# A change to a kernel

A Trainium2 kernel in raw Bass. Each change is traced through the code before it is run; then its result is given, and at the end why.

## The inputs

From the reference program:

~~~python
kernel_name = 'mk_recurrent_d1_jaxref_r4_b4a310'
~~~

The reference program's inputs, by name, type and shape:

~~~text
L0_attn_x: float32 [8, 512, 512]
L0_attn_Wq: float32 [512, 512]
L0_attn_Wk: float32 [512, 512]
L0_attn_Wv: float32 [512, 512]
L0_attn_Wo: float32 [512, 512]
L0_ffn_w_fc: float32 [2048, 512]
L0_ffn_w_proj: float32 [512, 2048]
~~~

## The kernel

This version passes the check below. Parts that the changes do not touch are left out, as marked.

~~~python
from contextlib import ExitStack
import concourse.bass as bass
from concourse import mybir
F32 = mybir.dt.float32
F16 = mybir.dt.float16
BF16 = mybir.dt.bfloat16
ALU = mybir.AluOpType
ACT = mybir.ActivationFunctionType
AX_X = mybir.AxisListType.X
RMAX = bass.bass_isa.ReduceOp.max
RADD = bass.bass_isa.ReduceOp.add
P = 128
NB, S, D = 8, 512, 512
H, DK = 16, 32
NF = DK // 2
F = 4 * D
NT = S // P
ND = D // P
FC = F // P
HS = P // NF
GH = P // DK
NG = H // GH
KS = 3 * DK
KM = KS + 2
ROPE_SHRINK = 1.0 / 16
LN_EPS, BIT_EPS = 1e-5, 1e-6
MASKED = -1e30
KEY_COLS = [0, 512, 1024, 896]
PROBS = 1280
PER_ROUND = {3: 2, 2: 2, 1: 4, 0: 8}
ROUNDS = [(i, h, PER_ROUND[i]) for i in (3, 2, 1, 0) for h in range(0, H, PER_ROUND[i])]
# ... lines 32 to 37 stand in the diff
        def sb(name, shape, dt):
            return ctx.enter_context(nc.sbuf_tensor(name, shape, dt))
        def sem(name):
            return ctx.enter_context(nc.semaphore(name))
        qkT = sb("qkT", [P, 2, 2, ND, 2, 2, P], F16)
        voT = sb("voT", [P, 2, 2, ND, D], F16)
        fcT = sb("fcT", [P, ND, F], F16)
        projT = sb("projT", [P, FC, D], F16)
        stacks = sb("stacks", [P, 2, H, S], F16)
        q_stack, k_stack = stacks[:, 0], stacks[:, 1]
        arena = sb("arena", [P, 2, GH, PROBS], F32)
        probs = arena[:]
        arena_f = arena[:].rearrange("p a b c -> p (a b c)")
        hid = arena_f[:, 0:8192].bitcast(F16).rearrange("p (s f t) -> p s f t", s=2, f=FC)
        rope_prods = arena_f[:, 8192:10240].rearrange("p (k t) -> p k t", k=4)
        result = rope_prods
        xr_buf = sb("xr_buf", [P, NT, D], F32)
        x_sb = xr_buf[:]
        rope_sum = xr_buf[:].rearrange("p (a b) t -> p a b t", a=2)
        xh_buf = sb("xh_buf", [P, NT, D], F32)
        xhat = xh_buf[:]
        gelu_out = xh_buf[:, 0:2, :]
        hid_f32 = xh_buf[:, 2:4, :]
        xT = sb("xT", [P, 2, ND, S], F16)
# ... lines 62 to 68 stand in the diff
        maxT = mix[0:2 * H, 1, 0:S // 2].bitcast(F16)
        split_buf = sb("split_buf", [P, 2, 4, S], F16)
        split_f = split_buf[:].rearrange("p a b t -> p (a b t)").bitcast(F32)
        squares = split_f[:, 0:1024].rearrange("p (a t) -> p a t", a=2)
# ... lines 73 to 75 left out
        c_diag = split_f[:, 1536:2048].rearrange("p (t n) -> p t n", t=NT)
        first_c_diag = mix[:, 1, :].rearrange("p (t n) -> p t n", t=NT)
        v_sb = sb("v_sb", [P, NT, D], F32)
        ctxT = sb("ctxT", [P, 2, NG, S], F16)
        gate = sb("gate", [P, NT, D], F32)
        resid = sb("resid", [P, 2, D], F32)
        w_rowsum = sb("w_rowsum", [P, D], F16)
        ident16 = sb("ident16", [P, P], F16)
# ... lines 84 to 90 stand in the diff
        ln = sb("ln", [P, 8, NT], F32)
        norm_c = sb("norm_c", [P, NT], F32)
        minus_half = sb("minus_half", [P, NT], F32)
        ffn = sb("ffn", [P, 12, NT], F32)
        gate_scale = sb("gate_scale", [P, 2, NT], F32)
        w_part = ffn[:].rearrange("p k t -> p (k t)")[:, 0:8]
        w_all = sb("w_all", [P, 6], F32)
        scl = sb("scl", [P, 20], F32)
        raw_attn = [gate[:], ctxT[:].rearrange("p a b t -> p (a b t)").bitcast(F32).rearrange("p (a t) -> p a t", a=ND),
                    v_sb[:], rope_prods]
        raw_fc = arena_f[:, 0:8192].rearrange("p (c d) -> p c d", c=FC)
# ... lines 102 to 104 left out
        below = gate[:].rearrange("p a t -> p (a t)").bitcast(F16).rearrange("p (a t) -> p a t", a=8)
        magnitudes = ctxT[:].rearrange("p a b t -> p (a b t)").bitcast(F32)
        banks = ctx.enter_context(nc.psum_tensor("banks", [P, 8, 512], F32))
        banks16 = banks[:].rearrange("p b c -> p (b c)").bitcast(F16).rearrange("p (b c) -> p b c", b=8)
        TURN_BANKS = (6, 7, 0, 1)
        st_region = [banks[:, 0:3, :].rearrange("p b c -> p (b c)"), banks[:, 3:6, :].rearrange("p b c -> p (b c)")]
        w_dma = [sem(f"w_dma{i}") for i in range(6)]
        tab_dma, ones_dma = sem("tab_dma"), sem("ones_dma")
        stood_alone = sem("stood_alone")
        consts = sem("consts")
        w_max_ready, w_max_all = sem("w_max_ready"), sem("w_max_all")
        w_abs_part, w_abs_ready, w_abs_all = sem("w_abs_part"), sem("w_abs_ready"), sem("w_abs_all")
        attn_scl_step, ffn_scl_step = sem("attn_scl_step"), sem("ffn_scl_step")
        w_hi_ready, w_unit_ready = sem("w_hi_ready"), sem("w_unit_ready")
        w_below_pool, w_below_dve = sem("w_below_pool"), sem("w_below_dve")
        w_turned, w_kept = sem("w_turned"), sem("w_kept")
        thresholds = sem("thresholds")
        rowsum_ps, rowsum_kept = sem("rowsum_ps"), sem("rowsum_kept")
        x_dma, out_dma, max_dma = sem("x_dma"), sem("out_dma"), sem("max_dma")
        resid_dma = [sem("resid_dma0"), sem("resid_dma1")]
        stack_dma = [sem("stack_dma0"), sem("stack_dma1")]
        bn_ready, mv_ready, ln_step = sem("bn_ready"), sem("mv_ready"), sem("ln_step")
        xhat_ready, diag_ready = sem("xhat_ready"), sem("diag_ready")
        xT_ps, xhi_ready, xlo_ready = sem("xT_ps"), sem("xhi_ready"), sem("xlo_ready")
        c_ps, rope_row_ready = sem("c_ps"), sem("rope_row_ready")
        qk_ps, rope_prod_ready, rope_sum_ready = sem("qk_ps"), sem("rope_prod_ready"), sem("rope_sum_ready")
        rot_hi_ready, rot_lo_ready = sem("rot_hi_ready"), sem("rot_lo_ready")
        v_ps, v_ready = sem("v_ps"), sem("v_ready")
        wo_ps, scaled_ready, result_ready = sem("wo_ps"), sem("scaled_ready"), sem("result_ready")
        fc_ps, gelu_ready, hid_ready = sem("fc_ps"), sem("gelu_ready"), sem("hid_ready")
        hid_hi_ready, hid_lo_ready = sem("hid_hi_ready"), sem("hid_lo_ready")
        sq_ready, sq_added, sq_ps = sem("sq_ready"), sem("sq_added"), sem("sq_ps")
        down_ps, down_kept = sem("down_ps"), sem("down_kept")
        s_ps, max_ready, max_hi, max_lo = sem("s_ps"), sem("max_ready"), sem("max_hi"), sem("max_lo")
        maxT_ps, maxT_ready = sem("maxT_ps"), sem("maxT_ready")
# ... lines 140 to 146 stand in the diff
        G_FC, G_PROJ, INV_G, THR, MTHR, BIT_EPS_G, HALF_GP = 10, 11, 12, 13, 15, 17, 18
        def col(c):
            return scl[:, c:c + 1]
        units = [("attn", m, o) for m in range(3) for o in range(ND)]
        n_first = len(units)
        units += [("fc", o) for o in range(0, FC, 2)]
# ... lines 153 to 161 left out
        def alone(eng):
            eng.sem_inc(stood_alone, 1)
        @block.sync
        def _(sp):
# ... lines 166 to 169 left out
            sp.dma_start(x_sb, x[0].rearrange("(t p) d -> p t d", p=P)).then_inc(x_dma, 16)
# ... lines 171 to 185 left out
            def body(b, first=False, last=False):
# ... lines 187 to 189 left out
                else:
                    sp.wait_ge(w_kept, n_units)
                    sp.dma_start(k_stack[KS:KM, :, :], ones16[:]).then_inc(ones_dma, 16)
                for pair in range(4):
                    stack, heads = (q_stack, k_stack)[pair // 2], slice(HS * (pair % 2), HS * (pair % 2 + 1))
                    if pair == 0 and not first:
                        sp.wait_ge(st_ps, b * H)
                    sp.wait_ge(rot_lo_ready, b * 8 + 2 * pair + 2)
                    order = ((0, 0, 1), (0, 1, 0))[pair // 2]
                    for third, part in enumerate(order):
                        for half in range(2):
                            row = third * DK + half * NF
                            sp.dma_start(stack[row:row + NF, heads, :], split_buf[:, pair % 2, 2 * part + half, :]
                                         ).then_inc(stack_dma[pair % 2], 16)
                if not last:
                    sp.dma_start(x_sb, x[b + 1].rearrange("(t p) d -> p t d", p=P)).then_inc(x_dma, 16)
# ... lines 206 to 208 left out
                sp.dma_start(q_stack[KS:KM, :, :], maxT[:, :]).then_inc(max_dma, 16)
            body(0, first=True)
            with sp.Fori(1, NB - 1) as b:
                body(b)
            body(NB - 1, last=True)
            load_resid(NB - 1, 0)
            load_resid(NB - 1, 1)
            store_result(NB - 1)
            sp.wait_ge(out_dma, NB * NT * 16)
        @block.tensor
        def _(pe):
            pe.wait_ge(consts, 1)
            def turn_weights(first, end):
                for u in range(first, end):
# ... lines 223 to 225 left out
                    for k in range(8):
                        mm = pe.transpose(banks16[:, TURN_BANKS[u % 4], k * P:(k + 1) * P],
                                          ring[:, u % 4, k // 4, (k % 4) * P:(k % 4 + 1) * P], ident16[:])
                    mm.then_inc(w_turned, 1)
            def ternary_row_sums():
                pe.wait_ge(w_kept, n_units)
                for f in range(FC):
                    mm = pe.matmul(banks[:, 6, :], ones16[:], projT[:, f, :], start=(f == 0), stop=(f == FC - 1))
                mm.then_inc(rowsum_ps, 1)
            def three_products(out_ap, hi_lo, n, key):
                for c in range(n):
                    for k, (a, r) in enumerate(((0, 0), (0, 1), (1, 0))):
                        lhs, rhs = hi_lo(a, r, c)
                        mm = pe.matmul(out_ap, lhs, rhs, start=(c == 0 and k == 0), stop=(c == n - 1 and k == 2))
                return mm
            def out_projection(b):
                for t in range(NT):
                    if t == 0:
                        pe.wait_ge(ctx_lo, b * NG + NG)
                    if t >= 2:
                        pe.wait_ge(scaled_ready, b * NT + t - 1)
                    three_products(banks[:, 6 + t % 2, :],
                                   lambda a, r, c: (ctxT[:, a, c, t * P:(t + 1) * P], voT[:, 1, r, c, :]),
                                   NG, "o").then_inc(wo_ps, 1)
            def turn_tokens(b, t, first=False):
                if t == 0 and not first:
                    pe.wait_ge(probs_ready, b * H - 1)
                if t == 3 and not first:
                    pe.wait_ge(probs_ready, b * H)
                pe.wait_ge(xhat_ready, b * NT + t + 1)
                for c in range(ND):
                    mm = pe.transpose(banks[:, X_BANKS[t], c * P:(c + 1) * P], xhat[:, t, c * P:(c + 1) * P], ident32[:])
                mm.then_inc(xT_ps, 1)
            def spread_norms(b, first=False):
                if first:
                    pe.wait_ge(w_kept, n_first)
                pe.wait_ge(diag_ready, b * NT + NT)
                for t in range(NT):
                    mm = pe.matmul(banks[:, 1, t * P:(t + 1) * P], ones32[:],
                                   (first_c_diag if first else c_diag)[:, t, :], start=True, stop=True)
                mm.then_inc(c_ps, 1)
            def body(b, first=False, last=False):
                for t in range(NT):
# ... lines 269 to 273 left out
                    three_products(banks[:, t % 2, :],
                                   lambda a, r, c: (xT[:, a, c, t * P:(t + 1) * P], voT[:, 0, r, c, :]),
                                   ND, "v").then_inc(v_ps, 1)
                for pair in range(4):
                    if pair == 2 and first:
# ... lines 279 to 281 left out
                    if pair >= 2:
                        pe.wait_ge(rope_prod_ready, b * 16 + 4 * (pair - 2) + 4)
                    for half in range(2):
                        three_products(banks[:, 2 + 2 * (pair % 2) + half, :],
                                       lambda a, r, c: (qkT[:, pair // 2, r, c, pair % 2, half, :], xT[:, a, c, :]),
# ... lines 287 to 289 left out
                for f in range(FC):
                    if f < 2:
                        pe.wait_ge(v_ready, b * NT + 3 + f)
                    else:
                        pe.wait_ge(gelu_ready, b * FC + f - 1)
                    for c in range(ND):
                        for part in range(2):
                            mm = pe.matmul(banks[:, f % 2, :], fcT[:, c, f * P:(f + 1) * P], xT[:, part, c, :],
                                           start=(c == 0 and part == 0), stop=(c == ND - 1 and part == 1))
                    mm.then_inc(fc_ps, 1)
                def down():
                    for t in range(NT):
                        if t == 0:
                            if first:
                                pe.wait_ge(rowsum_kept, 1)
                            else:
# ... lines 306 to 323 stand in the diff
                    if r == 0:
                        for s in stack_dma:
                            pe.wait_ge(s, (b + 1) * 192)
                        pe.wait_ge(rope_prod_ready, b * 16 + 16)
# ... lines 328 to 331 left out
                    for k in range(n):
                        bank, at = 2 + 2 * (r % 2) + k // per_bank, (k % per_bank) * keys
                        pe.matmul(banks[:, bank, at:at + keys], q_stack[0:KS, h0 + k, i * P:(i + 1) * P],
                                  k_stack[0:KS, h0 + k, 0:keys], start=True, stop=False)
                        mm = pe.matmul(banks[:, bank, at + i * P:at + keys], ident_bf[:], mask_q[:], start=False, stop=True)
                    mm.then_inc(s_ps, 1)
                    while given < DOWN_BESIDE_SCORES * (r + 1) // NR:
                        next(downs)
                        given += 1
                pe.wait_ge(max_lo, b + 1)
                for i in range(NT):
                    mm = pe.transpose(banks16[0:2 * H, 1, i * P:(i + 1) * P],
                                      max_parts[:, i].rearrange("p s h -> p (s h)"), ident16[:])
                mm.then_inc(maxT_ps, 1)
# ... lines 346 to 357 stand in the diff
                    if h == 0:
                        pe.wait_ge(max_dma, (b + 1) * 16)
                    if h == 1:
                        pe.wait_ge(sums_read, b + 1)
                    if h >= 2:
                        pe.wait_ge(probs_ready, b * H + h - 1)
# ... lines 364 to 378 stand in the diff
                    for bank in (6, 7):
                        for k in range(GH):
                            head = GH * g + k
                            lhs = v_sb[:, j, head * DK:(head + 1) * DK] if bank == 6 else ones32[:, 0:DK]
                            mm = pe.matmul(banks[k * DK:(k + 1) * DK, bank, j * P:S], lhs, probs[:, g % 2, k, at:at + n],
                                           start=(j == 0), stop=(j == NT - 1), tile_position=(0, k * DK))
                    if j == NT - 1:
                        mm.then_inc(pv_ps, 1)
                for g in range(NG + 1):
# ... lines 388 to 393 stand in the diff
                            if k == 0:
                                for t in range(3):
                                    turn_tokens(b + 1, t)
# ... lines 397 to 406 left out
            with pe.Fori(1, NB - 1) as b:
                body(b)
            body(NB - 1, last=True)
            out_projection(NB - 1)
        @block.scalar
        def _(act):
            def keep_weights(u):
# ... lines 414 to 416 left out
                if unit[0] == "fc":
                    dst = fcT[:, :, unit[1] * P:(unit[1] + 2) * P].rearrange("p c (o n) -> p o c n", o=2)
                    mm = nc.scalar.copy(dst, src.rearrange("p (o c n) -> p o c n", o=2, c=ND))
                elif unit[0] == "proj":
                    _, o, f = unit
                    mm = nc.scalar.copy(projT[:, 4 * f:4 * f + 8, o * P:(o + 1) * P], src.rearrange("p (f n) -> p f n", f=8))
                else:
                    _, m, o = unit
                    src = src.rearrange("p (s c n) -> p s c n", s=2, c=ND)
                    if m >= 2:
                        mm = nc.scalar.copy(voT[:, m - 2, :, :, o * P:(o + 1) * P], src)
                    for part, half in [(p, h) for p in range(2) for h in range(2)] if m < 2 else []:
                        part_src = src[:, part].rearrange("p c (h f two) -> p c f h two", h=GH, two=2)[:, :, :, :, half]
                        dst = qkT[:, m, part, :, o // 2, half, :].rearrange("p c (f h) -> p c f h", h=HS)
                        mm = nc.scalar.copy(dst[:, :, :, GH * (o % 2):GH * (o % 2) + GH], part_src)
                mm.then_inc(w_kept, 1)
            def sum_magnitudes(m, k):
                raw = (raw_fc, raw_proj)[m].rearrange("p c d -> p (c d)")
                act.wait_ge(w_dma[4 + m], 16)
                if m or k:
# ... lines 437 to 447 stand in the diff
                    nc.scalar.copy(xT[:, 0, :, t * P:(t + 1) * P],
                                   banks[:, X_BANKS[t], :].rearrange("p (c n) -> p c n", c=ND)).then_inc(xhi_ready, 1)
# ... lines 450 to 456 stand in the diff
                    if first:
                        sum_magnitudes(0, t)
                    act.wait_ge(v_ps, b * NT + t + 1)
                    nc.scalar.activation(v_sb[:, t, :], banks[:, t % 2, :], ACT.Copy, scale=norm_c[:, t:t + 1]).then_inc(v_ready, 1)
                if first:
# ... lines 462 to 466 left out
                    nc.scalar.copy(w_rowsum[:], banks[:, 6, :]).then_inc(rowsum_kept, 1)
                for pair in range(4):
                    for half in range(2):
                        act.wait_ge(rope_sum_ready, b * 8 + 2 * pair + half + 1)
                        if half == 0 and pair >= 2:
                            act.wait_ge(stack_dma[pair % 2], b * 192 + 96)
                        if half == 0 and pair == 0 and not first:
                            act.wait_ge(ctx_lo, b * NG)
                        nc.scalar.copy(split_buf[:, pair % 2, half, :], rope_sum[:, pair % 2, half, :]).then_inc(rot_hi_ready, 1)
                def square(f):
                    act.wait_ge(hid_ready, b * FC + f + 1)
# ... lines 478 to 480 left out
                    if f >= 3:
                        act.wait_ge(sq_added, b * (FC - 1) + f - 2)
                    dst = sq_sum[:] if f == 0 else squares[:, f % 2, :]
                    nc.scalar.activation(dst, hid_f32[:, f % 2, :], ACT.Square).then_inc(sq_ready, 1)
                for f in range(FC):
                    act.wait_ge(fc_ps, b * FC + f + 1)
                    if f >= 2:
                        act.wait_ge(hid_ready, b * FC + f - 1)
                    nc.scalar.activation(gelu_out[:, f % 2, :], banks[:, f % 2, :], ACT.Gelu, scale=col(G_FC)).then_inc(gelu_ready, 1)
# ... lines 490 to 504 stand in the diff
                    if h % GH == 0 and g == 1 and not first:
                        act.wait_ge(out_dma, b * NT * 16)
                    if h % GH == 0 and g >= 2:
# ... lines 508 to 520 stand in the diff
            body(NB - 1, last=True)
        @block.vector
        def _(dve):
            def largest(m):
# ... lines 525 to 527 left out
            def attn_step(k, ins):
                ins.then_inc(attn_scl_step, 1)
                dve.wait_ge(attn_scl_step, k)
            def split_weights(u):
                _, m, o = units[u]
                if u >= 4:
                    dve.wait_ge(w_turned, u - 3)
                nc.vector.tensor_scalar(ring[:, u % 4, 0, :], raw_attn[m][:, o, :], col(INV + m), None, ALU.mult).then_inc(w_hi_ready, 1)
                dve.wait_ge(w_hi_ready, u + 1 if u < n_first else u + 1 - n_tern)
                nc.vector.scalar_tensor_tensor(ring[:, u % 4, 1, :], raw_attn[m][:, o, :], col(INV + m), ring[:, u % 4, 0, :],
                                               ALU.mult, ALU.subtract).then_inc(w_unit_ready, 1)
            def ffn_scales(m):
                def step(k, ins):
                    ins.then_inc(ffn_scl_step, 1)
# ... lines 542 to 546 left out
                step(1, nc.vector.tensor_scalar(gamma, gamma, 1.0 / (F * D), None, ALU.mult))
                step(2, nc.vector.tensor_scalar(col(THR + m), gamma, BIT_EPS, 0.5, ALU.add, ALU.mult))
                if m == 0:
                    step(3, nc.vector.reciprocal(col(INV_G), gamma))
                    step(4, nc.vector.scalar_tensor_tensor(col(BIT_EPS_G), col(INV_G), BIT_EPS, col(INV_G), ALU.mult, ALU.mult))
                else:
                    step(3, nc.vector.tensor_scalar(col(HALF_GP), gamma, 0.5, None, ALU.mult))
                nc.vector.tensor_scalar(col(MTHR + m), col(THR + m), -1.0, None, ALU.mult).then_inc(thresholds, 1)
# ... lines 555 to 565 left out
            def remaining_weights():
                ffn_scales(0)
                for u in range(n_first, n_first + FC // 2):
                    ternary(u)
                ffn_scales(1)
                for u in range(n_first + FC // 2, n_first + n_tern):
# ... lines 572 to 575 left out
                nc.vector.tensor_tensor(col(SVO), col(S_V), col(S_O), ALU.mult).then_inc(attn_scl_step, 1)
# ... lines 577 to 583 left out
            nc.vector.scalar_tensor_tensor(col(EXP_SCALE), col(S_Q), DK ** -0.5 / ROPE_SHRINK ** 2, col(S_K),
                                           ALU.mult, ALU.mult).then_inc(attn_scl_step, 1)
            attn_step(3, nc.vector.reciprocal(scl[:, INV:INV + 3], scl[:, S_Q:S_Q + 3]))
            def statistics(b):
                dve.wait_ge(x_dma, b * 16 + 16)
                for t in range(NT):
                    nc.vector.bn_stats(bn[:, t, :], x_sb[:, t, :]).then_inc(bn_ready, 1)
                dve.wait_ge(bn_ready, b * NT + NT)
                alone(dve)
                for t in range(NT):
                    nc.vector.bn_aggr(mean_var[:, t, :], bn[:, t, :]).then_inc(mv_ready, 1)
            def finish_context(b, g, count):
                dve.wait_ge(pv_kept, count * 2)
# ... lines 597 to 604 stand in the diff
                                                   gate[:, t, :], ALU.mult, ALU.mult).then_inc(scaled_ready, 1)
            def split_tokens(b, first=False):
                for t in range(NT):
                    dve.wait_ge(xhi_ready, b * NT + t + 1)
                    tile = xT[:, :, :, t * P:(t + 1) * P]
                    nc.vector.tensor_tensor(tile[:, 1], banks[:, X_BANKS[t], :].rearrange("p (c n) -> p c n", c=ND), tile[:, 0],
# ... lines 611 to 619 stand in the diff
                    nc.vector.tensor_tensor(rope_row[:, k, :], banks[:, 1, :], rope_tab[:, k, :], ALU.mult).then_inc(rope_row_ready, 1)
            def body(b, first=False, last=False):
                if first:
# ... lines 623 to 628 stand in the diff
                        dve.wait_ge(rope_sum_ready, b * 8 + 2 * pair)
                    dve.wait_ge(qk_ps, b * 8 + 2 * pair + 2)
                    for k, (half, table) in enumerate(((0, 0), (1, 1), (0, 1), (1, 0))):
                        nc.vector.tensor_tensor(rope_prods[:, k, :], banks[:, 2 + 2 * (pair % 2) + half, :], rope_row[:, table, :],
                                                ALU.mult).then_inc(rope_prod_ready, 1)
                    if pair >= 2:
                        dve.wait_ge(rot_lo_ready, b * 8 + 2 * (pair - 2) + 2)
                    dve.wait_ge(rope_prod_ready, b * 16 + 4 * pair + 4)
                    for half, op in enumerate((ALU.subtract, ALU.add)):
                        nc.vector.tensor_tensor(rope_sum[:, pair % 2, half, :], rope_prods[:, 2 * half, :], rope_prods[:, 2 * half + 1, :],
                                                op).then_inc(rope_sum_ready, 1)
                if not first:
                    scale_by_gate(b - 1, b * 8 + 8)
                for f in range(FC):
                    dve.wait_ge(gelu_ready, b * FC + f + 1)
                    if f >= 2:
                        dve.wait_ge(sq_ready, b * FC + f - 1)
                    nc.vector.tensor_scalar(hid_f32[:, f % 2, :], gelu_out[:, f % 2, :], col(INV_G), None, ALU.mult).then_inc(hid_ready, 1)
                    dve.wait_ge(hid_ready, b * FC + f + 1)
                    nc.vector.tensor_copy(hid[:, 0, f, :], hid_f32[:, f % 2, :]).then_inc(hid_hi_ready, 1)
                    dve.wait_ge(hid_hi_ready, b * FC + f + 1)
                    nc.vector.tensor_tensor(hid[:, 1, f, :], hid_f32[:, f % 2, :], hid[:, 0, f, :], ALU.subtract).then_inc(hid_lo_ready, 1)
                for r, (i, h0, n) in enumerate(ROUNDS):
                    if r == 0:
                        dve.wait_ge(hid_lo_ready, b * FC + FC)
                    dve.wait_ge(s_ps, b * NR + r + 1)
                    keys = (i + 1) * P
                    src = banks[:, 2 + 2 * (r % 2):4 + 2 * (r % 2), 0:512 // keys * keys]
# ... lines 657 to 665 left out
                dve.wait_ge(maxT_ps, b + 1)
                nc.vector.tensor_copy(maxT[:, :], banks16[0:2 * H, 1, 0:S]).then_inc(maxT_ready, 1)
                if not last:
                    statistics(b + 1)
# ... lines 670 to 676 stand in the diff
                dve.wait_ge(sums_read, b + 1)
                n_step = 7
                def step(k, ins):
                    ins.then_inc(ffn_step, 1)
                    dve.wait_ge(ffn_step, b * n_step + k)
                step(1, nc.vector.tensor_tensor(msq, mean, mean, ALU.mult))
                step(2, nc.vector.tensor_tensor(var, ex2, msq, ALU.subtract))
                nc.vector.tensor_scalar(var_eps, var, col(BIT_EPS_G), None, ALU.add).then_inc(var_ready, 1)
                step(3, nc.vector.tensor_scalar(neg_mean, mean, -1.0, None, ALU.mult))
                step(4, nc.vector.reciprocal(var_inv, var))
                step(5, nc.vector.tensor_tensor(nan_if_0, var, var_inv, ALU.mult))
                dve.wait_ge(rstd_ready, b + 1)
# ... lines 689 to 696 stand in the diff
                        dve.wait_ge(ctx_ready, b * NG + g)
                    if g >= 2:
                        dve.wait_ge(ctx_lo, b * NG + g - 1)
                    dve.wait_ge(pv_ps, b * NG + g + 1)
                    nc.vector.tensor_copy(ctx_f32[:, g % 2, :], banks[:, 6, :]).then_inc(pv_kept, 1)
# ... lines 702 to 717 stand in the diff
            split_tokens(0, first=True)
            body(0, first=True)
# ... lines 720 to 726 stand in the diff
            nc.gpsimd.memset(ones16[:], 1.0)
            nc.gpsimd.memset(ident16[:], 0.0)
# ... lines 729 to 741 stand in the diff
                a1, r1, sq, v2, a2, r2, rr, shift = (ln[:, k, :] for k in range(8))
                def step(k, ins):
                    ins.then_inc(ln_step, 1)
                    pool.wait_ge(ln_step, b * LN_STEPS + 1 + k)
                    alone(pool)
                pool.wait_ge(mv_ready, b * NT + NT)
                if not first:
                    pool.wait_ge(v_ready, b * NT)
                    pool.wait_ge(diag_ready, b * NT)
                alone(pool)
                step(1, nc.gpsimd.tensor_scalar(a1, var, LN_EPS, None, ALU.add))
                step(2, nc.gpsimd.tensor_tensor(r1, a1, minus_half[:], ALU.pow))
                step(3, nc.gpsimd.tensor_tensor(sq, r1, r1, ALU.mult))
                step(4, nc.gpsimd.tensor_tensor(v2, sq, var, ALU.mult))
                step(5, nc.gpsimd.tensor_scalar(a2, v2, BIT_EPS, None, ALU.add))
                step(6, nc.gpsimd.tensor_tensor(r2, a2, minus_half[:], ALU.pow))
                step(7, nc.gpsimd.tensor_tensor(rr, r1, r2, ALU.mult))
# ... lines 759 to 766 stand in the diff
                    pool.wait_ge(scaled_ready, b * NT + t + 1)
                    nc.gpsimd.tensor_tensor(result[:, t, :], result[:, t, :], resid[:, t % 2, :], ALU.add).then_inc(result_ready, 1)
            def body(b, first=False, last=False):
                for pair in range(4):
                    for half in range(2):
                        pool.wait_ge(rot_hi_ready, b * 8 + 2 * pair + half + 1)
                        nc.gpsimd.tensor_tensor(split_buf[:, pair % 2, 2 + half, :], rope_sum[:, pair % 2, half, :],
                                                split_buf[:, pair % 2, half, :], ALU.subtract).then_inc(rot_lo_ready, 1)
                if not first:
                    add_x(b - 1)
                for f in range(1, FC):
                    pool.wait_ge(sq_ready, b * FC + f + 1)
                    if f >= 2:
                        pool.wait_ge(sq_added, b * (FC - 1) + f - 1)
                    nc.gpsimd.tensor_tensor(sq_sum[:], sq_sum[:], squares[:, f % 2, :], ALU.add).then_inc(sq_added, 1)
                pool.wait_ge(var_ready, b + 1)
# ... lines 783 to 797 stand in the diff
                pool.wait_ge(thresholds, m + 1)
                for k in range(m * n_tern // 2, (m + 1) * n_tern // 2):
                    if k >= 4:
                        pool.wait_ge(w_unit_ready, n_first + k - 3)
# ... lines 802 to 806 left out
            with pool.Fori(1, NB - 1) as b:
                body(b)
            body(NB - 1, last=True)
            add_x(NB - 1)
_INS = ["L0_attn_x", "L0_attn_Wq", "L0_attn_Wk", "L0_attn_Wv", "L0_attn_Wo", "L0_ffn_w_fc", "L0_ffn_w_proj"]
def rope_tables():
    import numpy as np
    inv_freq = np.exp(np.float32(-np.log(10000.0)) * np.arange(0, DK, 2, dtype=np.float32) / np.float32(DK))
    angle = np.arange(S, dtype=np.float32)[None, :] * np.repeat(inv_freq.astype(np.float32), HS)[:, None]
    return [np.ascontiguousarray(f(angle).astype(np.float32) * np.float32(ROPE_SHRINK)) for f in (np.cos, np.sin)]
def kernel(**inputs):
# ... lines 818 to 828 left out
    args.append(nc.dram_tensor("out_0_dram", (NB, S, D), F32, kind="ExternalOutput").ap())
# ... lines 830 to 832 left out
~~~

## The check

Each version is built for the chip and then run in the instruction-level simulator with its race detector on. The run must end, and the outputs must be finite and agree with the reference within bounds. A version can fail by a data race, a semaphore race, a deadlock, NaN or inf, wrong values, a read of memory that it has not written, or a refusal by the build. The simulator fills memory that was never written with NaN and refuses most reads of bytes that still belong to an earlier tile.

## Change 1, to the kernel above

~~~diff
--- before.py
+++ after.py
@@ -32,6 +32,7 @@
 NR = len(ROUNDS)
 DOWN_MATMULS = 2 * FC
 DOWN_BESIDE_SCORES = (NT - 1) * DOWN_MATMULS - 8
+DOWN_BESIDE_EXP = 12
 X_BANKS = (3, 4, 5, 2)
 def program(nc, x, w_q, w_k, w_v, w_o, w_fc, w_proj, rope_cos, rope_sin, out):
     with ExitStack() as ctx:
@@ -62,7 +63,7 @@
         rope_tab = sb("rope_tab", [P, 2, S], F32)
         mix = sb("mix", [P, 2, S], F32)
         rope_row = mix[:]
-        tanh_sb = mix[:]
+        tanh_sb = xr_buf[:]
         neg_max = mix[:, 0, 0:NT * H].rearrange("p (i h) -> p i h", i=NT)
         max_parts = mix[:, 0, 64:128].bitcast(F16).rearrange("p (i s h) -> p i s h", i=NT, s=2)
         bn = mix[:, 0, 128:128 + 6 * NT].rearrange("p (t k) -> p t k", t=NT)
@@ -84,7 +85,6 @@
         ident_bf = sb("ident_bf", [P, P], BF16)
         ident32 = sb("ident32", [P, P], F32)
         mask_q = sb("mask_q", [P, P], BF16)
-        mask_k = sb("mask_k", [P, P], BF16)
         ones32 = sb("ones32", [P, P], F32)
         ones16 = sb("ones16", [P, P], F16)
         mean_var = sb("mean_var", [P, NT, 2], F32)
@@ -140,7 +140,7 @@
         sums_read, ffn_step, var_ready, rstd_ready = sem("sums_read"), sem("ffn_step"), sem("var_ready"), sem("rstd_ready")
         ln_ready = sem("ln_ready")
         centred, tanh_ready, gate_ready = sem("centred"), sem("tanh_ready"), sem("gate_ready")
-        st_ps, probs_ready, pv_ps = sem("st_ps"), sem("probs_ready"), sem("pv_ps")
+        st_ps, probs_ready, probs_masked, pv_ps = sem("st_ps"), sem("probs_ready"), sem("probs_masked"), sem("pv_ps")
         pv_kept, inv_ready, ctx_ready = sem("pv_kept"), sem("inv_ready"), sem("ctx_ready")
         ctx_hi, ctx_lo = sem("ctx_hi"), sem("ctx_lo")
         S_Q, S_K, S_V, S_O, INV, EXP_SCALE, SVO = 0, 1, 2, 3, 4, 8, 9
@@ -306,18 +306,21 @@
                                 pe.wait_ge(scaled_ready, b * NT)
                             pe.wait_ge(gelu_ready, b * FC + FC)
                         if t >= 2:
-                            pe.wait_ge(down_kept, b * NT + t - 1)
-                        for f in range(FC):
-                            for part in range(2):
-                                if t == 0 and part == 0:
-                                    pe.wait_ge(hid_lo_ready, b * FC + f + 1)
-                                lhs = hid[:, part, f, t * P:(t + 1) * P]
-                                ends = dict(start=(f == 0 and part == 0), stop=(f == FC - 1 and part == 1))
+                            pe.wait_ge(down_kept, b * 2 + t - 1)
+                        order = [(f, part) for f in range(FC) for part in range(2)]
+                        if t == NT - 1:
+                            order = [(f, part) for part in range(2) for f in range(FC)]
+                        for f, part in order:
+                            if t == 0 and part == 0:
+                                pe.wait_ge(hid_lo_ready, b * FC + f + 1)
+                            lhs = hid[:, part, f, t * P:(t + 1) * P]
+                            ends = dict(start=(f == 0 and part == 0), stop=(f == FC - 1 and part == 1))
+                            if t < NT - 1:
                                 pe.matmul(banks[:, 0, t:t + 1], lhs, ones16[:, 0:1], **ends)
-                                mm = pe.matmul(banks[:, 6 + t % 2, :], lhs, projT[:, f, :], **ends)
-                                if ends["stop"]:
-                                    mm.then_inc(down_ps, 1)
-                                yield
+                            mm = pe.matmul(banks[:, 6 + t % 2, :], lhs, projT[:, f, :], **ends)
+                            if ends["stop"]:
+                                mm.then_inc(down_ps, 1)
+                            yield
                 downs = down()
                 given = 0
                 for r, (i, h0, n) in enumerate(ROUNDS):
@@ -346,12 +349,17 @@
                 while given < (NT - 1) * DOWN_MATMULS:
                     next(downs)
                     given += 1
+                for f in range(FC):
+                    for part in range(2):
+                        pe.matmul(banks[:, 0, NT - 1:NT], hid[:, part, f, S - P:S], ones16[:, 0:1],
+                                  start=(f == 0 and part == 0), stop=(f == FC - 1 and part == 1))
                 pe.wait_ge(sq_added, b * (FC - 1) + FC - 1)
                 for t in range(NT):
                     mm = pe.matmul(banks[:, 0, NT + t:NT + t + 1], sq_sum[:, t * P:(t + 1) * P], ones32[:, 0:1], start=True, stop=True)
                 mm.then_inc(sq_ps, 1)
-                for _ in downs:
-                    pass
+                while given < NT * DOWN_MATMULS - DOWN_BESIDE_EXP:
+                    next(downs)
+                    given += 1
                 def scores(h):
                     if h == 0 and first:
                         pe.wait_ge(ones_dma, 16)
@@ -364,15 +372,14 @@
                     ps = st_region[(h + 1) % 2]
                     for j in (0, 1, 3, 2):
                         at, n = KEY_COLS[j], S - j * P
-                        pe.matmul(ps[:, at:at + n], k_stack[0:KM, h, j * P:(j + 1) * P], q_stack[0:KM, h, j * P:S],
-                                  start=True, stop=False)
-                        mm = pe.matmul(ps[:, at:at + P], ident_bf[:], mask_k[:], start=False, stop=True)
+                        mm = pe.matmul(ps[:, at:at + n], k_stack[0:KM, h, j * P:(j + 1) * P], q_stack[0:KM, h, j * P:S],
+                                       start=True, stop=True)
                     mm.then_inc(st_ps, 1)
                 def weigh(g, j):
                     if j == 0:
-                        pe.wait_ge(probs_ready, b * H + GH * (g + 1))
+                        pe.wait_ge(probs_masked, b * H + GH * (g + 1))
                         if g == 0:
-                            pe.wait_ge(down_kept, b * NT + NT)
+                            pe.wait_ge(centred, b * NT + NT)
                         else:
                             pe.wait_ge(pv_kept, (b * NG + g) * 2)
                     at, n = KEY_COLS[j], S - j * P
@@ -388,6 +395,8 @@
                     for k in range(GH):
                         if g < NG:
                             scores(GH * g + k)
+                        for _ in range(DOWN_BESIDE_EXP // (GH - 1) if g == 0 and k < GH - 1 else 0):
+                            next(downs)
                         if g > 0 and k > 0:
                             weigh(g - 1, k - 1)
                         if g == NG and not last:
@@ -437,11 +446,10 @@
                     act.wait_ge(w_abs_part, 4 * m + k)
                 nc.scalar.activation(magnitudes, raw[:, k * 2048:(k + 1) * 2048], ACT.Abs,
                                      accum_out=w_part[:, 4 * m + k:4 * m + k + 1]).then_inc(w_abs_part, 1)
-            def normalise(b):
+            def normalise(b, t):
                 act.wait_ge(ln_ready, b + 1)
-                for t in range(NT):
-                    nc.scalar.activation(xhat[:, t, :], x_sb[:, t, :], ACT.Identity, scale=ln[:, 6, t:t + 1],
-                                         bias=ln[:, 7, t:t + 1]).then_inc(xhat_ready, 1)
+                nc.scalar.activation(xhat[:, t, :], x_sb[:, t, :], ACT.Identity, scale=ln[:, 6, t:t + 1],
+                                     bias=ln[:, 7, t:t + 1]).then_inc(xhat_ready, 1)
             def split_tokens(b):
                 for t in range(NT):
                     act.wait_ge(xT_ps, b * NT + t + 1)
@@ -450,7 +458,8 @@
             for u in range(n_first):
                 keep_weights(u)
                 if u == 7:
-                    normalise(0)
+                    for t in range(NT):
+                        normalise(0, t)
             split_tokens(0)
             def body(b, first=False, last=False):
                 for t in range(NT):
@@ -490,15 +499,9 @@
                     if f >= 1:
                         square(f - 1)
                 square(FC - 1)
-                for t in range(NT):
+                for t in range(2):
                     act.wait_ge(down_ps, b * NT + t + 1)
                     nc.scalar.copy(gate[:, t, :], banks[:, 6 + t % 2, :]).then_inc(down_kept, 1)
-                def tanh(t):
-                    act.wait_ge(centred, b * NT + t + 1)
-                    if t >= 2:
-                        act.wait_ge(gate_ready, b * NT + t - 1)
-                    nc.scalar.activation(tanh_sb[:, t % 2, :], gate[:, t, :], ACT.Tanh,
-                                         scale=gate_scale[:, 0, t:t + 1]).then_inc(tanh_ready, 1)
                 for h in range(H):
                     g = h // GH
                     act.wait_ge(st_ps, b * H + h + 1)
@@ -508,13 +511,14 @@
                         act.wait_ge(pv_ps, b * NG + g - 1)
                     nc.scalar.activation(probs[:, g % 2, h % GH, :], st_region[(h + 1) % 2][:, 0:PROBS], ACT.Exp,
                                          scale=col(EXP_SCALE)).then_inc(probs_ready, 1)
-                    if h in (5, 9):
-                        tanh((h - 5) // 2)
-                        tanh((h - 5) // 2 + 1)
-                    if h == 7 and not last:
-                        normalise(b + 1)
+                    if not last and h in (5, 7, 9, 11):
+                        normalise(b + 1, (h - 5) // 2)
                 if not last:
                     split_tokens(b + 1)
+                for t in range(NT):
+                    act.wait_ge(centred, b * NT + NT)
+                    nc.scalar.activation(tanh_sb[:, t, :], gate[:, t, :], ACT.Tanh,
+                                         scale=gate_scale[:, 0, t:t + 1]).then_inc(tanh_ready, 1)
             body(0, first=True)
             with act.Fori(1, NB - 1) as b:
                 body(b)
@@ -597,8 +601,10 @@
                 nc.vector.reciprocal(inv_sums, inv_sums).then_inc(inv_ready, 1)
                 dve.wait_ge(inv_ready, count)
                 nc.vector.tensor_tensor(ctx_f32[:, g % 2, :], ctx_f32[:, g % 2, :], inv_sums, ALU.mult).then_inc(ctx_ready, 1)
-            def scale_by_gate(b, sums):
+            def scale_by_gate(b, sums, final=False):
                 dve.wait_ge(rope_sum_ready, sums)
+                if final:
+                    dve.wait_ge(gate_ready, b * NT + NT)
                 for t in range(NT):
                     dve.wait_ge(wo_ps, b * NT + t + 1)
                     nc.vector.scalar_tensor_tensor(result[:, t, :], banks[:, 6 + t % 2, :], gate_scale[:, 1, t:t + 1],
@@ -611,9 +617,6 @@
                                             ALU.subtract).then_inc(xlo_ready, 1)
                 if first:
                     dve.wait_ge(mv_ready, NT)
-                else:
-                    dve.wait_ge(gate_ready, b * NT)
-                if first:
                     dve.wait_ge(tab_dma, 32)
                 dve.wait_ge(c_ps, b + 1)
                 for k in range(2):
@@ -623,6 +626,8 @@
                     remaining_weights()
                 dve.wait_ge(rope_row_ready, b * 2 + 2)
                 for pair in range(4):
+                    if pair == 0 and not first:
+                        dve.wait_ge(gate_ready, b * NT)
                     if pair == 0 and first:
                         dve.wait_ge(w_unit_ready, n_units)
                     if pair >= 1:
@@ -670,7 +675,6 @@
                 mean, ex2 = ffn[:, 0, :], ffn[:, 1, :]
                 neg_mean, msq, var, var_eps = (ffn[:, k, :] for k in range(2, 6))
                 var_inv, nan_if_0, rstd, half_scale = (ffn[:, k, :] for k in range(6, 10))
-                dve.wait_ge(down_ps, b * NT + NT)
                 dve.wait_ge(sq_ps, b + 1)
                 nc.vector.tensor_scalar(ffn[:, 0:2, :].rearrange("p k t -> p (k t)"), banks[:, 0, 0:2 * NT], 1.0 / F, None,
                                         ALU.mult).then_inc(sums_read, 1)
@@ -689,8 +693,12 @@
                 step(6, nc.vector.scalar_tensor_tensor(gate_scale[:, 0, :], rstd, col(HALF_GP), nan_if_0, ALU.mult, ALU.mult))
                 step(7, nc.vector.tensor_scalar(gate_scale[:, 1, :], gate_scale[:, 0, :], col(SVO), None, ALU.mult))
                 for t in range(NT):
-                    dve.wait_ge(down_kept, b * NT + t + 1)
-                    nc.vector.scalar_tensor_tensor(gate[:, t, :], w_rowsum[:], neg_mean[:, t:t + 1], gate[:, t, :],
+                    if t < 2:
+                        dve.wait_ge(down_kept, b * 2 + t + 1)
+                    else:
+                        dve.wait_ge(down_ps, b * NT + t + 1)
+                    nc.vector.scalar_tensor_tensor(gate[:, t, :], w_rowsum[:], neg_mean[:, t:t + 1],
+                                                   gate[:, t, :] if t < 2 else banks[:, 6 + t % 2, :],
                                                    ALU.mult, ALU.add).then_inc(centred, 1)
                 def keep_context(g):
                     if g >= 1:
@@ -702,16 +710,15 @@
                     nc.vector.tensor_copy(inv_sums, banks[:, 7, :]).then_inc(pv_kept, 1)
                 def finish_gate(t):
                     dve.wait_ge(tanh_ready, b * NT + t + 1)
-                    nc.vector.scalar_tensor_tensor(gate[:, t, :], tanh_sb[:, t % 2, :], 1.0, gate[:, t, :],
+                    nc.vector.scalar_tensor_tensor(gate[:, t, :], tanh_sb[:, t, :], 1.0, gate[:, t, :],
                                                    ALU.add, ALU.mult).then_inc(gate_ready, 1)
                 for g in range(NG):
                     keep_context(g)
                     if g == 2 and not last:
                         split_tokens(b + 1)
                     finish_context(b, g, b * NG + g + 1)
-                    if g == 0 or g == 1:
-                        finish_gate(2 * g)
-                        finish_gate(2 * g + 1)
+                for t in range(NT):
+                    finish_gate(t)
             statistics(0)
             for u in range(n_first):
                 split_weights(u)
@@ -720,7 +727,7 @@
             with dve.Fori(1, NB - 1) as b:
                 body(b)
             body(NB - 1, last=True)
-            scale_by_gate(NB - 1, NB * 8)
+            scale_by_gate(NB - 1, NB * 8, final=True)
         @block.gpsimd
         def _(pool):
             nc.gpsimd.memset(ones32[:], 1.0)
@@ -729,13 +736,11 @@
             nc.gpsimd.memset(ident_bf[:], 0.0)
             nc.gpsimd.memset(ident32[:], 0.0)
             nc.gpsimd.memset(mask_q[:], 0.0)
-            nc.gpsimd.memset(mask_k[:], 0.0)
             nc.gpsimd.memset(minus_half[:], -0.5).then_inc(ln_step, 1)
             pool.wait_ge(ln_step, 1)
             for ident in (ident16, ident_bf, ident32):
                 nc.gpsimd.affine_select(ident[:], ident[:], [[-1, P]], ALU.not_equal, 1.0, base=0, channel_multiplier=1)
-            nc.gpsimd.affine_select(mask_q[:], mask_q[:], [[-1, P]], ALU.is_ge, MASKED, base=0, channel_multiplier=1)
-            nc.gpsimd.affine_select(mask_k[:], mask_k[:], [[1, P]], ALU.is_ge, MASKED, base=0, channel_multiplier=-1).then_inc(consts, 1)
+            nc.gpsimd.affine_select(mask_q[:], mask_q[:], [[-1, P]], ALU.is_ge, MASKED, base=0, channel_multiplier=1).then_inc(consts, 1)
             LN_STEPS = 9
             def normalise(b, first=False):
                 mean, var = mean_var[:, :, 0], mean_var[:, :, 1]
@@ -759,8 +764,12 @@
                 step(8, nc.gpsimd.tensor_tensor(shift, mean, rr, ALU.mult))
                 step(9, nc.gpsimd.tensor_tensor(norm_c[:], a2, r2, ALU.mult))
                 nc.gpsimd.tensor_scalar(shift, shift, -1.0, None, ALU.mult).then_inc(ln_ready, 1)
-                for t in range(NT):
-                    nc.gpsimd.tensor_scalar((first_c_diag if first else c_diag)[:, t, :], ident32[:], norm_c[:, t:t + 1], None, ALU.mult).then_inc(diag_ready, 1)
+            def norm_diagonals(b, first=False):
+                pool.wait_ge(ln_ready, b + 1)
+                alone(pool)
+                for t in range(NT):
+                    nc.gpsimd.tensor_scalar((first_c_diag if first else c_diag)[:, t, :], ident32[:], norm_c[:, t:t + 1], None,
+                                            ALU.mult).then_inc(diag_ready, 1)
             def add_x(b):
                 for t in range(NT):
                     pool.wait_ge(resid_dma[t % 2], b * 32 + 16 * (t // 2) + 16)
@@ -783,15 +792,34 @@
                 nc.gpsimd.tensor_tensor(ffn[:, 8, :], ffn[:, 5, :], minus_half[:], ALU.pow).then_inc(rstd_ready, 1)
                 if not last:
                     normalise(b + 1)
-                for g in range(NG):
+                def mask(g):
+                    for k in range(GH):
+                        pool.wait_ge(probs_ready, b * H + GH * g + k + 1)
+                        alone(pool)
+                        head = probs[:, g % 2, k, :]
+                        for blocks in (head[:, 0:1024].rearrange("p (j c) -> p j c", c=512)[:, :, 0:P],
+                                       head[:, KEY_COLS[3]:KEY_COLS[3] + 2 * P].rearrange("p (j c) -> p j c", c=P)):
+                            ins = nc.gpsimd.affine_select(blocks, blocks, [[0, 2], [1, P]], ALU.is_ge, 0.0, base=0, channel_multiplier=-1)
+                        ins.then_inc(probs_masked, 1)
+                def split_context(g):
                     pool.wait_ge(ctx_ready, b * NG + g + 1)
                     alone(pool)
                     nc.gpsimd.tensor_copy(ctxT[:, 0, g, :], ctx_f32[:, g % 2, :]).then_inc(ctx_hi, 1)
                     pool.wait_ge(ctx_hi, b * NG + g + 1)
                     nc.gpsimd.tensor_tensor(ctxT[:, 1, g, :], ctx_f32[:, g % 2, :], ctxT[:, 0, g, :], ALU.subtract).then_inc(ctx_lo, 1)
+                mask(0)
+                if not last:
+                    norm_diagonals(b + 1)
+                mask(1)
+                mask(2)
+                split_context(0)
+                mask(3)
+                for g in range(1, NG):
+                    split_context(g)
             pool.wait_ge(w_max_ready, 3)
             nc.gpsimd.partition_all_reduce(scl[:, S_Q:S_Q + 3], w_all[:, 0:3], P, RMAX).then_inc(w_max_all, 1)
             normalise(0, first=True)
+            norm_diagonals(0, first=True)
             for m in range(2):
                 pool.wait_ge(w_abs_ready, m + 1)
                 nc.gpsimd.partition_all_reduce(col(G_FC + m), w_all[:, 4 + m:5 + m], P, RADD).then_inc(w_abs_all, 1)
~~~

### Trace

1. Hunks in diff order:
   - Adds `DOWN_BESIDE_EXP = 12`.
   - `tanh_sb` moves from `mix` to `xr_buf` (shared with `x_sb` and `rope_sum`).
   - `mask_k` is dropped and semaphore `probs_masked` is added.
   - PE `down()`: `down_kept` now counts 2 per batch, t=3 runs part-outer, and its column sum becomes a separate loop into bank 0.
   - The last 12 down matmuls (bank 7) move between `scores(0..3)`.
   - `scores` loses its mask matmul. `weigh` waits `probs_masked` and `centred`.
   - ACT: `normalise(b, t)` at h=5,7,9,11, gate copies only for t<2, tanh after `split_tokens`.
   - DVE: `gate_ready` waits move, the `down_ps` wait before the sums goes, centring of t=2,3 reads banks 6,7, and `finish_gate` runs after the group loop.
   - Pool: `norm_diagonals` is split out, `mask(g)` edits `probs`, and `split_context` is reordered.

2. Does the delayed down product read `hid` after exp overwrites it? `hid` is `arena_f[:, 0:8192]` and `probs` is the whole arena, 1280 floats a head. The calls before scores stop at given = 128-12 = 116. The t=3 group has then done 20 of 32: part 0 f=0..15 and part 1 f=0..3. The rest is part 1, f=4..15, at float offset 4096+256f+192: f=4 is 5312..5375 and f=15 is 8128..8191. Exp for h=0..3 writes 0..5119. Even f=3, at 5056, is already issued before `scores(0)`. Exp h=4 writes from 5120 after `st_ps` b*16+5, and `scores(4)` follows all 12 (4 after each of k=0,1,2). The Trainium skill says matmuls complete in program order, so the offsets keep the accesses apart.

3. Does the generator deliver all of t=3? 116+12 = 128 calls. `start` is at (0,0), first, and `stop` at (15,1), last in the new order, and `down_ps` is incremented before the last yield. Bank 7 sees no other writer in between, since region 1 is banks 3..5 and region 0 is banks 0..2.

4. Column sums: t=0,1,2 finish at given=96, but t=3 starts before 116, with its sum done by the loop placed at 96. Columns 0..3 are successive closed groups, followed by the `sq_sum` columns. By the Trainium skill's PSUM page a start clears bits and not data, so closed columns survive. `sq_ps` rides on a later PE matmul, hence `dve.wait_ge(sq_ps, b + 1)` covers all eight columns without `down_ps`. `scores(1)`, the first to touch bank 0, keeps its `sums_read` wait.

5. Banks 6 and 7: t=2 waits `down_kept` 2b+1 and t=3 waits 2b+2, and ACT gives exactly two per batch. DVE reads bank 6 at `down_ps` 4b+3 and bank 7 at 4b+4. `weigh(0,0)` rewrites both only after `centred` 4b+4. DVE writing `gate[2]`, `gate[3]` follows its own older reads in `scale_by_gate(b-1)`, separated by `scaled_ready`, the PE down start and `down_ps`. One PSUM and one SBUF input are legal on this engine.

6. `tanh_sb` in `xr_buf`: who else still uses those bytes? `bn_stats(b+1)` reads finish before `mv_ready`, then `ln_ready`, which ACT waits. ACT's `normalise` reads are followed by `split_tokens`, waiting `xT_ps`, itself behind `xhat_ready`. In the last batch the older users are `rope_sum` reads, ended by `rot_lo_ready`, stack DMAs and scores. Afterwards `finish_gate` reads on DVE, and `gate_ready` b*4 is awaited at pair 0, before `rope_sum` is written. The next x DMA waits `rot_lo_ready`, later still. This alias closes.

7. `mix`: the removed wait in `split_tokens` guarded only the old tanh bytes. `rope_row` over `bn`, `max_parts` and `maxT` needs earlier reads finished. `c_ps` comes from PE after `max_dma` and `maxT_ps`, and `ln_ready` follows the `bn` readers. The final `scale_by_gate` has its own `gate_ready` NB*4 wait.

8. Mask geometry: diagonal blocks start at 0, 512, 1024, 896. The first view yields 0 and 512; the second, `head[:, 896:1152]`, gives 896 and 1024. The predicate is c-p >= 0, keeping query >= key, fill 0: the former mask's relation. Fill replaces rather than multiplies. Could exp overflow in a discarded entry? The row maximum covers causal keys only, so overflow needs a scaled difference above about 88. With layer-normed activations and DK=32 this looks remote, though the input scale is in no printed line.

9. Two selects per head, one increment on the second. Pool queues are FIFO per Q7 core and each core serves its own partitions. The increment completes when all cores have finished the second, hence also the first. GpSimd touches SBUF only here. Exp into a reused slot waits `pv_ps`, which follows `weigh`, which follows `probs_masked`.

10. Deadlock walk for b=1. Pool: `mask(0)` needs exp 0..3. Exp 1 needs `sums_read`, which needs `sq_ps`. `rstd_ready` precedes `mask(0)`, so DVE reaches `centred` 8 after the down steps. `weigh(0)` then runs, giving `pv_ps` 5, which releases exp h=8. `mask(1)` needs exp 7; `weigh(1)` needs that and `keep_context(0)`. `mask(2)` needs exp 11. `keep_context(2)` needs `ctx_lo` 5, from `split_context(0)` right after `mask(2)`. `weigh(2)` needs `pv_kept` 12 from `keep_context(1)`. Exp 12 needs `pv_ps` 6. `mask(3)` needs exp 15 only. `weigh(3)` needs `keep_context(2)`, before DVE enters `split_tokens`. Its `c_ps` therefore needs nothing DVE still owes, wherever the left-out lines place `spread_norms`. `keep_context(3)` needs `ctx_lo` 6, after `mask(3)`. ACT reaches tanh after `split_tokens`. No cycle.

11. `norm_diagonals(b+1)` comes later than before, after `ln_ready`; `norm_c` was settled by `step(9)`. `c_diag` is float 1536..2047 of `split_f`, next overwritten by Pool's pair 1 low parts, behind `rope_sum_ready` and so `c_ps`. The exact places of `ctx_f32` and `inv_sums` are in left-out lines; the three 1024+512+512 parts fit.

12. Correction to step 4: the loop for t=3's sum is issued after 96, before the 116 calls continue. All `hid` lows were already awaited in t=0, so nothing is read early. SBUF shrinks by one mask tile.

13. Weighing: the riskiest new access is the late down matmul beside exp, closed by the part-outer order and offset 5312 >= 5120. The tanh alias is closed by `gate_ready`. Remaining doubt is exp overflow on unmasked scores and left-out lines. The forecast is a pass.

Verdict before the run: it passes the check (chance of passing: 85 in 100).

### Result

The version passed the check.

## Why change 1 passed

A near version failed with a data race:

~~~text
RaceCondition: Single-core race (core 0)
WRITE(arena) without proper synchronization with prior op READ(arena) which is PE instruction #965, but this WRITE is only synchronized with PE instructions through #964.
Prior Instruction I-1362 :  PE Matmult out=[dt.float32@banks_set+3584:[[4096, 128], [1, 512]]] in=[dt.float16@projT_set+7168:[[8192, 128], [1, 512]], dt.float16@arena_set+7552:[[20480, 128], [1, 128]]] start_tensor_calc=False stop_tensor_calc=False tile_size=(128, 128) tile_position=(0, 0) 
[cut]
~~~

From that version to this one (the hunks that bear on the fault; 3 others are left out):

~~~diff
--- before.py
+++ after.py
@@ -308,16 +308,18 @@
                         if t >= 2:
                             pe.wait_ge(down_kept, b * 2 + t - 1)
-                        for f in range(FC):
-                            for part in range(2):
-                                if t == 0 and part == 0:
-                                    pe.wait_ge(hid_lo_ready, b * FC + f + 1)
-                                lhs = hid[:, part, f, t * P:(t + 1) * P]
-                                ends = dict(start=(f == 0 and part == 0), stop=(f == FC - 1 and part == 1))
-                                if t < NT - 1:
-                                    pe.matmul(banks[:, 0, t:t + 1], lhs, ones16[:, 0:1], **ends)
-                                mm = pe.matmul(banks[:, 6 + t % 2, :], lhs, projT[:, f, :], **ends)
-                                if ends["stop"]:
-                                    mm.then_inc(down_ps, 1)
-                                yield
+                        order = [(f, part) for f in range(FC) for part in range(2)]
+                        if t == NT - 1:
+                            order = [(f, part) for part in range(2) for f in range(FC)]
+                        for f, part in order:
+                            if t == 0 and part == 0:
+                                pe.wait_ge(hid_lo_ready, b * FC + f + 1)
+                            lhs = hid[:, part, f, t * P:(t + 1) * P]
+                            ends = dict(start=(f == 0 and part == 0), stop=(f == FC - 1 and part == 1))
+                            if t < NT - 1:
+                                pe.matmul(banks[:, 0, t:t + 1], lhs, ones16[:, 0:1], **ends)
+                            mm = pe.matmul(banks[:, 6 + t % 2, :], lhs, projT[:, f, :], **ends)
+                            if ends["stop"]:
+                                mm.then_inc(down_ps, 1)
+                            yield
                 downs = down()
                 given = 0
~~~

`hid` occupies `arena_f[:, 0:8192]`, and `probs` is the whole arena. Exp for head h in group 0 overwrites floats 1280h to 1280h+1279, while 12 down matmuls are still issued beside the first scores, four after each of `scores(0)`, `scores(1)` and `scores(2)`.

The protecting line is `order = [(f, part) for part in range(2) for f in range(FC)]` for t=3. It leaves the low parts f=4..15 for last, at floats 5312 to 8191. Heads 0 to 3 write only up to 5119. Head 4 writes from 5120, and its `scores(4)` is issued after all 12.

The near version kept f outermost, so its last 12 were f=10..15, both parts. The message names `arena_set+7552` and `projT_set+7168` into bank 7. In f16, 7552 = 14*512 + 384, so this is part 0, f=14, t=3, at floats 3776 to 3839. It is the ninth of the 12, the first issued after `scores(2)`.

The writer is not named. It is likely Exp of head 2, which writes 2560 to 3839 once `scores(2)` increments `st_ps`. That fits synchronisation through #964 with the read at #965. The rule is from the message: a write by another engine must be synchronized with the earlier read of its bytes. The offsets are from the code.

On a chip. No chip run of this version is shown, and a pass in the simulator leaves that open.

The trace in hindsight. Step 2 decided it, and its figures recount: 116 calls given, 20 of t=3 done, f=4 at 5312, head 4 from 5120. Step 7 leaves out that the removed wait for `gate_ready` at `b * NT` also confirmed the `gate` writes that `scale_by_gate` later reads, as the pair 0 wait does now; but for every batch except the last, the `rope_sum_ready` wait in `scale_by_gate`, met by sums that DVE issues after `finish_gate`, covers them in any case. The removed wait never ran for the last batch; there `finish_gate` used to precede the last `ctx_ready`, and now that it follows, the `final` wait covers those writes. The pass settles the overflow doubt of step 8 for the test inputs only, and the walk of step 10 in the simulator. Step 11 rested on the left-out places of `ctx_f32` and `inv_sums`, and steps 7 and 10 on the left-out call of `spread_norms`.

To carry over. When matmuls are moved beside writes that reuse their operand's buffer, compute each remaining matmul's byte range against every write released before it is issued; the loop order decides which ranges remain.
